# A change to a kernel

A Trainium2 kernel in Tile for eight cores. Each change is traced through the code before it is run; then its result is given, and at the end why.

## The inputs

From the reference program:

~~~python
kernel_name = 'mk_decoder_preln_d1_seqx_r8_41138e'
~~~

The reference program's inputs, by name, type and shape, before any split over the cores:

~~~text
x: bfloat16 [32, 64, 512]
ctx_1024: bfloat16 [32, 64, 128]
mask_SxS2_ff0: bfloat16 [64, 64]
L0_attn_in_proj_w: bfloat16 [18560, 512]
L0_attn_conv_w: bfloat16 [10240, 1, 4]
L0_attn_conv_b: bfloat16 [10240]
L0_attn_dt_bias: bfloat16 [128]
L0_attn_A_log: bfloat16 [128]
L0_attn_D: bfloat16 [128]
L0_attn_norm_w: bfloat16 [8192]
L0_attn_out_w: bfloat16 [512, 8192]
L0_ffn_A: bfloat16 [4, 16, 512]
L0_ffn_B: bfloat16 [4, 512, 16]
L0_ffn_Wr: bfloat16 [4, 512]
~~~

## The kernel

This version passes the check below.

~~~python
import concourse.bass as bass
from concourse import mybir
from concourse.masks import make_identity
AF = mybir.ActivationFunctionType
ALU = mybir.AluOpType
AX = mybir.AxisListType
BF = mybir.dt.bfloat16
F32 = mybir.dt.float32
CORES = ("core_a", "core_b", "hbm")
GROUPS = [list(range(8))]
EPS = 1e-5
def input_shard_spec():
    return {
        "x": (CORES, None, None),
        "ctx_1024": (CORES, None, None),
        "L0_attn_dt_bias": (CORES,),
        "L0_attn_A_log": (CORES,),
        "L0_attn_D": (CORES,),
        "L0_attn_norm_w": (CORES,),
        "L0_attn_out_w": (None, CORES),
    }
def kernel(tc, ins, outs):
    nc = tc.nc
    out = outs[0]
    x_in = ins["x"]
    w_in = ins["L0_attn_in_proj_w"]
    cw_in = ins["L0_attn_conv_w"]
    cb_in = ins["L0_attn_conv_b"]
    V, S, G, T = nc.vector, nc.scalar, nc.gpsimd, nc.tensor
    from contextlib import ExitStack
    with ExitStack() as es:
        cst = es.enter_context(tc.sbuf_pool(name="cst", bufs=1))
        wk = es.enter_context(tc.sbuf_pool(name="wk", bufs=2))
        prt = es.enter_context(tc.sbuf_pool(name="prt", bufs=1))
        raw_es = ExitStack()
        raw = raw_es.enter_context(tc.sbuf_pool(name="raw", bufs=1))
        pp = es.enter_context(tc.psum_pool(name="pp", bufs=2))
        def psA(shape, dt=F32, name="psA"):
            return pp.tile(shape, dt, tag="A", bufs=2, name=name)
        def psS(shape, dt=F32, name="psS"):
            return pp.tile(shape, dt, tag="S", bufs=2, name=name)
        x_raw = cst.tile([128, 2, 512], BF, name="x_raw")
        nc.sync.dma_start(out=x_raw[:], in_=x_in[:, :, :].rearrange("(q s) t c -> (s t) q c", q=2))
        pid = nc.sync.partition_id()
        w_raw = raw.tile([128, 18, 512], BF, name="w_raw")
        wdt_raw = raw.tile([16, 512], BF, name="wdt_raw")
        cw = cst.tile([128, 10, 4], BF, name="cw")
        cbBC = cst.tile([128, 2], BF, name="cbBC")
        ow_raw = raw.tile([128, 4, 1024], BF, name="ow_raw")
        nc.sync.dma_start(out=w_raw[:, 16, :], in_=w_in[bass.ds(pid * 128 + 16384, 128), :])
        nc.sync.dma_start(out=w_raw[:, 17, :], in_=w_in[bass.ds(pid * 128 + 17408, 128), :])
        wx = w_in[bass.ds(pid * 1024 + 8192, 1024), :].rearrange("(c p) h -> p c h", p=128)
        wz = w_in[bass.ds(pid * 1024, 1024), :].rearrange("(c p) h -> p c h", p=128)
        nc.sync.dma_start(out=w_raw[:, 8:12, :], in_=wx[:, 0:4, :])
        nc.sync.dma_start(out=wdt_raw[:], in_=w_in[bass.ds(pid * 16 + 18432, 16), :])
        nc.sync.dma_start(out=w_raw[:, 12:16, :], in_=wx[:, 4:8, :])
        nc.sync.dma_start(out=cw[:, 8, :], in_=cw_in[bass.ds(pid * 128 + 8192, 128), :, :].rearrange("p o k -> p (o k)"))
        nc.sync.dma_start(out=cw[:, 9, :], in_=cw_in[bass.ds(pid * 128 + 9216, 128), :, :].rearrange("p o k -> p (o k)"))
        nc.sync.dma_start(out=cw[:, 0:8, :], in_=cw_in[bass.ds(pid * 1024, 1024), :, :].rearrange("(c p) o k -> p c (o k)", p=128))
        nc.sync.dma_start(out=w_raw[:, 0:8, :], in_=wz)
        nc.sync.dma_start(out=cbBC[:, 0:1], in_=cb_in[bass.ds(pid * 128 + 8192, 128)].unsqueeze(1))
        nc.sync.dma_start(out=cbBC[:, 1:2], in_=cb_in[bass.ds(pid * 128 + 9216, 128)].unsqueeze(1))
        cbx = cst.tile([128, 8, 64], BF, name="cbx")
        V.memset(cbx[:], 0.0)
        for r in range(2):
            nc.sync.dma_start(out=cbx[64 * r:64 * r + 1, :, :],
                              in_=cb_in[bass.ds(pid * 1024, 1024)].rearrange("(c r d) -> r c d", r=2, d=64)[r:r + 1])
        nc.sync.dma_start(out=ow_raw[:], in_=ins["L0_attn_out_w"][:, :].rearrange("(c p) k -> p c k", p=128))
        dtb = cst.tile([128, 16], BF, name="dtb")
        alog = cst.tile([128, 16], BF, name="alog")
        dsk = cst.tile([128, 16], BF, name="dsk")
        for t_, nm in ((alog, "L0_attn_A_log"), (dtb, "L0_attn_dt_bias"), (dsk, "L0_attn_D")):
            S.dma_start(out=t_[:], in_=ins[nm][:].unsqueeze(0).broadcast_to([128, 16]))
        nw = cst.tile([128, 8], BF, name="nw")
        ctxr = cst.tile([128, 4, 128], BF, name="ctxr")
        msk = cst.tile([128, 64], BF, name="msk")
        fa = cst.tile([68, 512], BF, name="fa")
        fb = cst.tile([128, 4, 4, 16], BF, name="fb")
        nc.sync.dma_start(out=nw[:], in_=ins["L0_attn_norm_w"][:].rearrange("(c p) -> p c", p=128))
        for r in range(2):
            nc.sync.dma_start(out=ctxr[64 * r:64 * r + 64], in_=ins["ctx_1024"][:, :, :].rearrange("s t c -> t s c"))
        for r in range(2):
            nc.sync.dma_start(out=msk[64 * r:64 * r + 64], in_=ins["mask_SxS2_ff0"][:, :])
        nc.sync.dma_start(out=fa[0:64, :], in_=ins["L0_ffn_A"][:, :, :].rearrange("e r f -> (e r) f"))
        nc.sync.dma_start(out=fa[64:68, :], in_=ins["L0_ffn_Wr"][:, :])
        for e in range(4):
            nc.sync.dma_start(out=fb[:, :, e, :], in_=ins["L0_ffn_B"][e].rearrange("(c p) r -> p c r", p=128))
        ident = cst.tile([128, 128], BF, name="ident")
        make_identity(nc, ident[:])
        mhalf = cst.tile([128, 1], F32, name="mhalf")
        G.memset(mhalf[:], -0.5)
        trig = cst.tile([128, 128], BF, name="trig")
        G.memset(trig[:], 1.0)
        G.affine_select(out=trig[:], in_=trig[:], pattern=[[-1, 128]], compare_op=ALU.is_gt, fill=0.0, base=0, channel_multiplier=1)
        G.memset(trig[64:128, 0:64], 0.0)
        tri = cst.tile([128, 64], BF, name="tri")
        G.memset(tri[:], 1.0)
        for r in range(2):
            G.affine_select(out=tri[64 * r:64 * r + 64, :], in_=tri[64 * r:64 * r + 64, :], pattern=[[1, 64]],
                            compare_op=ALU.is_ge, fill=0.0, base=0, channel_multiplier=-1)
        onez = cst.tile([128, 64], BF, name="onez")
        G.memset(onez[:], 0.0)
        for r in range(2):
            G.memset(onez[64 * r:64 * r + 1, :], 1.0)
        XP, BP = [], []
        for b in range(1):
            t_ = cst.tile([128, 8, 8, 67], BF, name=f"xp{b}")
            G.memset(t_[:, :, :, 0:3], 0.0)
            XP.append(t_)
            t2 = cst.tile([128, 2, 8, 67], BF, name=f"bp{b}")
            G.memset(t2[:, :, :, 0:3], 0.0)
            BP.append(t2)
        es.enter_context(tc.manual_schedule(engines={mybir.EngineType.PE, mybir.EngineType.Activation, mybir.EngineType.DVE}))
        def ln_stats(src, n=128):
            st = wk.tile([n, 6], F32, tag="ln_st", name="ln_st")
            mv = wk.tile([n, 2], F32, tag="ln_mv", name="ln_mv")
            rs = wk.tile([n, 1], F32, tag="ln_rs", name="ln_rs")
            V.bn_stats(st[:], src)
            V.bn_aggr(mv[:], st[:])
            V.tensor_scalar(rs[:], mv[:, 1:2], EPS, None, op0=ALU.add)
            G.tensor_tensor(rs[:], rs[:], mhalf[0:n, :], op=ALU.pow)
            return mv, rs
        def ln_apply(src, dst, mv, rs):
            V.tensor_scalar(dst, src, mv[:, 0:1], rs[:, 0:1], op0=ALU.subtract, op1=ALU.mult)
        xn = raw.tile([128, 2, 512], BF, name="xn")
        snd = [raw.tile([128, 512], BF, name=f"snd{q}") for q in range(2)]
        xT = [cst.tile([128, 8, 4, 128], BF, name=f"xT{q}") for q in range(2)]
        lst = [ln_stats(x_raw[:, q, :]) for q in range(2)]
        for q in range(2):
            ln_apply(x_raw[:, q, :], xn[:, q, :], *lst[q])
            tp = psA([128, 4, 128], BF, name="tp")
            for k in range(4):
                T.transpose(tp[:, k, :], xn[:, q, 128 * k:128 * k + 128], ident[:])
            V.tensor_copy(snd[q][:], tp[:].rearrange("p k t -> p (k t)"))
            with tc.collective(replica_groups=GROUPS, shared_outs=[xT[q][:]], sems=1) as cc:
                inc = cc.remote_dma_broadcast_einops(
                    xT[q][:].rearrange("p r k t -> p r (k t)"), snd[q][:],
                    remote_sem=cc.sems[0], repeat="R p c -> S p R c")
                cc.wait_inc(cc.sems[0], inc, acquire=[xT[q][:]])
        I2 = cst.tile([128, 64], BF, name="I2")
        V.tensor_tensor(I2[:], ident[:, 0:64], ident[:, 64:128], op=ALU.add)
        I4 = cst.tile([128, 32], BF, name="I4")
        V.tensor_tensor(I4[:], I2[:, 0:32], I2[:, 32:64], op=ALU.add)
        Aneg = cst.tile([128, 16], F32, name="Aneg")
        S.activation(Aneg[:], alog[:], AF.Exp)
        V.tensor_scalar(Aneg[:], Aneg[:], -1.0, None, op0=ALU.mult)
        WT = cst.tile([128, 4, 18, 128], BF, name="WT")
        WdT = cst.tile([128, 4, 16], BF, name="WdT")
        npr = [0]
        def wprep(c):
            tp = pp.tile([128, 4, 128], BF, tag=("A", "E")[npr[0] // 2 % 2], bufs=2, name="tp")
            for k in range(4):
                T.transpose(tp[:, k, :], w_raw[:, c, 128 * k:128 * k + 128], ident[:])
            if npr[0] % 2:
                S.copy(WT[:, :, c, :], tp[:])
            else:
                V.tensor_copy(WT[:, :, c, :], tp[:])
            npr[0] += 1
        for c in (16, 17, 8, 9, 10, 11):
            wprep(c)
        tp = psS([128, 4, 16], BF, name="tpd")
        for k in range(4):
            T.transpose(tp[:, k, :], wdt_raw[:, 128 * k:128 * k + 128], ident[0:16, 0:16])
        V.tensor_copy(WdT[:], tp[:])
        for c in (12, 13, 14, 15):
            wprep(c)
        dts, dAs = [], []
        def dtcalc(pc):
            pd = psS([128, 8, 16], F32, name="pd")
            for t in range(8):
                for k in range(4):
                    T.matmul(pd[:, t, :], xT[pc][:, t, k, :], WdT[:, k, :], start=(k == 0), stop=(k == 3))
            v = wk.tile([128, 8, 16], F32, name="dtv", bufs=1)
            V.tensor_tensor(v[:], pd[:], dtb[:].unsqueeze(1).broadcast_to([128, 8, 16]), op=ALU.add)
            dt = cst.tile([128, 8, 16], F32, name=f"dt{pc}")
            av = wk.tile([128, 8, 16], F32, name="dtav", bufs=1)
            V.scalar_tensor_tensor(av[:], v[:], -1.0, v[:], op0=ALU.mult, op1=ALU.max)
            S.activation(av[:], av[:], AF.Exp, scale=-1.0)
            S.activation(av[:], av[:], AF.Ln, bias=1.0)
            V.scalar_tensor_tensor(dt[:], v[:], 0.0, av[:], op0=ALU.max, op1=ALU.add)
            dA = cst.tile([128, 8, 16], BF, name=f"dA{pc}")
            V.tensor_tensor(dA[:], dt[:], Aneg[:].unsqueeze(1).broadcast_to([128, 8, 16]), op=ALU.mult)
            dts.append(dt)
            dAs.append(dA)
        cwf = cst.tile([128, 2, 4], F32, name="cwf")
        V.tensor_copy(cwf[:], cw[:, 8:10, :])
        cbf = cst.tile([128, 2], F32, name="cbf")
        dgx = cst.tile([128, 4, 8, 64], BF, name="dgx")
        for k in range(4):
            G.tensor_tensor(dgx[:, k], I2[:].unsqueeze(1).broadcast_to([128, 8, 64]),
                            cw[:, 0:8, k].unsqueeze(2).broadcast_to([128, 8, 64]), op=ALU.mult)
        triE = cst.tile([128, 64, 16], BF, name="triE")
        V.tensor_copy(triE[:], tri[:].unsqueeze(2).broadcast_to([128, 64, 16]))
        DI = cst.tile([128, 16, 64], BF, name="DI")
        G.tensor_tensor(DI[:], I2[:].unsqueeze(1).broadcast_to([128, 16, 64]),
                        dsk[:].unsqueeze(2).broadcast_to([128, 16, 64]), op=ALU.mult)
        OWT = cst.tile([128, 8, 4, 128], BF, name="OWT")
        nwf = cst.tile([128, 8], F32, name="nwf")
        def owprep():
            V.tensor_copy(nwf[:], nw[:])
            for c in range(8):
                tp = psS([128, 4, 128], BF, name="tp")
                for k in range(4):
                    T.transpose(tp[:, k, :], ow_raw[:, k, 128 * c:128 * c + 128], ident[:])
                V.tensor_scalar(OWT[:, c], tp[:], nwf[:, c:c + 1], None, op0=ALU.mult)
                yield
        bd = cst.tile([128, 4], BF, name="bd")
        msk4d = cst.tile([128, 64], BF, name="msk4d")
        kT = raw.tile([128, 16, 64], BF, name="kT")
        Kb = cst.tile([128, 16, 4, 64], BF, name="Kb")
        Vb = cst.tile([128, 32, 2, 17], BF, name="Vb")
        fAT = cst.tile([128, 4, 68], BF, name="fAT")
        fBT = cst.tile([64, 4, 128], BF, name="fBT")
        crep = raw.tile([64, 32, 4, 16], BF, name="crep")
        def attn_consts():
            for r in range(2):
                G.memset(bd[64 * r:64 * r + 64, :], 1.0)
                G.affine_select(out=bd[64 * r:64 * r + 64, :], in_=bd[64 * r:64 * r + 64, :], pattern=[[-16, 4]], compare_op=ALU.is_ge, fill=0.0, base=0, channel_multiplier=1)
                G.affine_select(out=bd[64 * r:64 * r + 64, :], in_=bd[64 * r:64 * r + 64, :], pattern=[[16, 4]], compare_op=ALU.is_ge, fill=0.0, base=15, channel_multiplier=-1)
            G.tensor_copy(crep[:], ctxr[0:64].rearrange("p s (g d) -> p (s g) d", d=16).unsqueeze(2).broadcast_to([64, 32, 4, 16]))
            G.memset(Vb[:], 0.0)
            for r in range(2):
                G.tensor_copy(Vb[64 * r:64 * r + 64, :, r, 0:16], ctxr[64 * r:64 * r + 64].rearrange("p s (g d) -> p (s g) d", d=16))
                G.memset(Vb[64 * r:64 * r + 64, :, r, 16:17], 1.0)
            V.tensor_scalar(msk4d[:], msk[:], 4.0, None, op0=ALU.mult)
            yield
            crepf = crep[:].rearrange("p a b d -> p (a b d)")
            for s in range(4):
                tp = psS([128, 4, 64], F32, name="tpk")
                for ct in range(4):
                    o_ = (s * 4 + ct) * 128
                    T.matmul(tp[:, ct, :], crepf[:, o_:o_ + 128], ident[0:64, 0:64], start=True, stop=True)
                V.tensor_copy(kT[:, 4 * s:4 * s + 4, :], tp[:])
                G.tensor_tensor(Kb[:, 4 * s:4 * s + 4], kT[:, 4 * s:4 * s + 4, :].unsqueeze(2).broadcast_to([128, 4, 4, 64]),
                                bd[:].unsqueeze(1).unsqueeze(3).broadcast_to([128, 4, 4, 64]), op=ALU.mult)
                yield
            tp = psS([128, 4, 68], BF, name="tpf")
            for k in range(4):
                T.transpose(tp[:, k, :], fa[:, 128 * k:128 * k + 128], ident[0:68, 0:68])
            V.tensor_copy(fAT[:], tp[:])
            yield
            tp = psS([64, 4, 128], BF, name="tpf2")
            for k in range(4):
                T.transpose(tp[:, k, :], fb[:, k].rearrange("p e r -> p (e r)"), ident[:])
            V.tensor_copy(fBT[:], tp[:])
            yield
        part = [prt.tile([128, 8, 512], BF, name="part0"), None]
        ev = [None, None]
        class Q:
            pass
        def mkq(qi):
            q = Q()
            q.pc, q.hf = qi // 2, qi % 2
            q.xT = xT[q.pc][:, 4 * q.hf:4 * q.hf + 4]
            q.xp, q.bp = XP[0], BP[0]
            q.dt = dts[q.pc][:, 4 * q.hf:4 * q.hf + 4]
            q.dA = dAs[q.pc][:, 4 * q.hf:4 * q.hf + 4]
            q.bc = wk.tile([128, 2, 512], BF, name="bc")
            q.sz = wk.tile([128, 8, 512], BF, name="sz", bufs=1)
            q.xs = wk.tile([128, 4, 1024], BF, name="xs", bufs=1)
            q.L = [None] * 4
            q.xdt = [None] * 4
            q.py = [None] * 4
            q.g = [None] * 4
            return q
        def inproj(q, c):
            ps = psA([128, 512], F32, name="pin")
            for k in range(4):
                T.matmul(ps[:], WT[:, k, c, :], q.xT[:, :, k, :], start=(k == 0), stop=(k == 3))
            return ps
        def do_bc(q):
            for b in range(2):
                ps = inproj(q, 16 + b)
                V.tensor_copy(q.bp[:, b, :, 3:67], ps[:].rearrange("p (s t) -> p s t", t=64))
            q.ac = []
            for b in range(2):
                ac = wk.tile([128, 8, 64], F32, name="bcac", bufs=2)
                V.tensor_scalar(ac[:], q.bp[:, b, :, 0:64], cwf[:, b, 0:1], None, op0=ALU.mult)
                for k in range(1, 4):
                    V.scalar_tensor_tensor(ac[:], q.bp[:, b, :, k:k + 64], cwf[:, b, k:k + 1], ac[:], op0=ALU.mult, op1=ALU.add)
                q.ac.append(ac)
        def do_bcsilu(q):
            for b in range(2):
                S.activation(q.bc[:, b, :], q.ac[b][:].rearrange("p s t -> p (s t)"), AF.Silu, bias=cbf[:, b:b + 1])
        def do_x(q, c):
            ps = inproj(q, 8 + c)
            S.copy(q.xp[:, c, :, 3:67], ps[:].rearrange("p (s t) -> p s t", t=64))
        def do_z(q, c):
            ps = inproj(q, c)
            S.activation(q.sz[:, c, :], ps[:], AF.Silu)
        def do_rh(q, t):
            rh = wk.tile([128, 64, 16], BF, name="rh")
            V.tensor_tensor(rh[:], triE[:], q.dA[:, t].unsqueeze(1).broadcast_to([128, 64, 16]), op=ALU.mult)
            return rh
        def do_e(q, t):
            rh = do_rh(q, t)
            L = wk.tile([128, 16, 64], BF, name="L", bufs=5)
            for e in range(2):
                pe = pp.tile([128, 32, 16], F32, tag="E", bufs=2, name="pe")
                T.matmul(pe[:], trig[:], rh[:, 32 * e:32 * e + 32, :], start=True, stop=True)
                S.activation(L[:, :, 32 * e:32 * e + 32], pe[:].rearrange("p i h -> p h i"), AF.Exp)
            q.L[t] = L
        def do_cb(q, t):
            pcb = psS([128, 64], F32, name="pcb")
            for s in range(2):
                o_ = t * 128 + s * 64
                T.matmul(pcb[64 * s:64 * s + 64, :], q.bc[:, 0, o_:o_ + 64], q.bc[:, 1, o_:o_ + 64], start=True, stop=True)
            cbm = wk.tile([128, 64], BF, name="cbm")
            V.tensor_tensor(cbm[:], pcb[:], tri[:], op=ALU.mult)
            L = q.L[t]
            V.tensor_tensor(L[:], L[:], cbm[:].unsqueeze(1).broadcast_to([128, 16, 64]), op=ALU.mult)
        def do_conv(q, t):
            pc_ = [pp.tile([128, 512], F32, tag=f"cv{r}", bufs=1, name=f"cv{r}") for r in range(2)]
            for s in range(2):
                for r in range(2):
                    T.matmul(pc_[r][64 * s:64 * s + 64, :], onez[64 * r:64 * r + 64, :],
                             cbx[64 * r:64 * r + 64].rearrange("p c d -> p (c d)"), start=True, stop=False, skip_group_check=True)
            for c in range(8):
                for k in range(4):
                    for r in range(2):
                        for s in range(2):
                            T.matmul(pc_[r][64 * s:64 * s + 64, 64 * c:64 * c + 64],
                                     q.xp[64 * r:64 * r + 64, c, 2 * t + s, k:k + 64],
                                     dgx[64 * r:64 * r + 64, k, c, :], start=False, stop=(k == 3), skip_group_check=True)
            for r in range(2):
                S.activation(q.xs[:, t].rearrange("p (c r d) -> p r c d", r=2, d=64)[:, r],
                             pc_[r][:].rearrange("p (c d) -> p c d", d=64), AF.Silu)
            xdt = wk.tile([128, 16, 64], BF, name="xdt")
            V.tensor_tensor(xdt[:], q.xs[:, t].rearrange("p (h d) -> p h d", d=64),
                            q.dt[:, t].unsqueeze(2).broadcast_to([128, 16, 64]), op=ALU.mult)
            q.xdt[t] = xdt
        def do_y(q, t):
            py = [pp.tile([128, 8, 64], F32, tag="E", bufs=2, name="py") for s in range(2)]
            xdt, L = q.xdt[t], q.L[t]
            for c in range(8):
                for kind in range(2):
                    for s in range(2):
                        for r in range(2):
                            h = 2 * c + r
                            sl = slice(64 * s, 64 * s + 64)
                            if kind == 0:
                                T.matmul(py[s][64 * r:64 * r + 64, c, :], xdt[sl, h, :], L[sl, h, :], start=True, stop=False, skip_group_check=True)
                            else:
                                T.matmul(py[s][64 * r:64 * r + 64, c, :], q.xs[sl, t, 64 * h:64 * h + 64], DI[sl, h, :], start=False, stop=True, skip_group_check=True)
            g = wk.tile([128, 8, 128], BF, name="g")
            for s in range(2):
                o_ = t * 128 + s * 64
                V.tensor_tensor(g[:, :, 64 * s:64 * s + 64], py[s][:], q.sz[:, :, o_:o_ + 64], op=ALU.mult)
            q.g[t] = g
        def do_out(q, t):
            g = q.g[t]
            pg = psS([128, 32], F32, name="pg")
            po = psS([128, 512], F32, name="po")
            for c in range(8):
                for j in range(4):
                    T.matmul(pg[32 * j:32 * j + 32, :], g[:, c, 32 * j:32 * j + 32], g[:, c, 32 * j:32 * j + 32],
                             start=(c == 0), stop=(c == 7), tile_position=(0, 32 * j), skip_group_check=True)
            for c in range(8):
                T.matmul(po[:], g[:, c, :], OWT[:, c].rearrange("p k m -> p (k m)"), start=(c == 0), stop=(c == 7))
            dsc = wk.tile([128, 32], BF, name="dsc")
            ss = wk.tile([128, 1], F32, name="ss")
            V.scalar_tensor_tensor(dsc[:], pg[:], 1.0, I4[:], op0=ALU.mult, op1=ALU.mult, accum_out=ss[:])
            V.tensor_scalar(ss[:], ss[:], 1.0 / 1024, EPS, op0=ALU.mult, op1=ALU.add)
            G.tensor_tensor(ss[:], ss[:], mhalf[:], op=ALU.pow)
            S.activation(part[q.pc][:, 4 * q.hf + t, :], po[:], AF.Copy, scale=ss[:, 0:1])
        reds = [None, None]
        def rscat(pc):
            red = wk.tile([128, 512], BF, name="red", bufs=2)
            with tc.collective(replica_groups=GROUPS, shared_outs=[red[:]], shared_ins=[part[pc][:]], sems=1) as cc:
                inc = cc.remote_dma_broadcast_einops(red[:], part[pc][:], remote_sem=cc.sems[0],
                                                     reduce="R p S c -> S p c", op=ALU.add)
                cc.wait_inc(cc.sems[0], inc, acquire=[red[:]], acquire_for_writing=[part[pc][:]])
            reds[pc] = red
        def tail(pc):
            red = reds[pc]
            x1 = wk.tile([128, 512], F32, name="x1", bufs=1)
            V.tensor_tensor(x1[:], red[:], x_raw[:, pc, :], op=ALU.add)
            qn = wk.tile([128, 512], BF, name="qn", bufs=1)
            st = ln_stats(x1[:])
            ln_apply(x1[:], qn[:], *st)
            yield
            tq = psS([128, 4, 128], BF, name="tq")
            for k in range(4):
                T.transpose(tq[:, k, :], qn[:, 128 * k:128 * k + 128], ident[:])
            qT = wk.tile([128, 4, 128], BF, name="qT", bufs=1)
            V.tensor_copy(qT[:], tq[:])
            yield
            x2 = wk.tile([128, 512], F32, name="x2", bufs=1)
            prs = [None] * 4
            pv = [None]
            def av(ct):
                pr = prs[ct]
                tpp = psA([128, 4, 128], BF, name="tpp")
                for j in range(4):
                    T.transpose(tpp[:, j, :], pr[:, 128 * j:128 * j + 128], ident[:])
                pT = wk.tile([128, 4, 128], BF, name="pT")
                S.copy(pT[:], tpp[:])
                return pT
            def av2(ct, pT):
                if ct % 2 == 0:
                    pv[0] = psS([128, 16, 17], F32, name="pv")
                for j in range(4):
                    hp = (ct % 2) * 4 + j
                    gidx = 2 * ct + j // 2
                    for s in range(2):
                        T.matmul(pv[0][64 * s:64 * s + 64, 2 * hp:2 * hp + 2, :], pT[:, j, 64 * s:64 * s + 64],
                                 Vb[:, (2 * pc + s) * 8 + gidx], start=True, stop=True, skip_group_check=True)
                if ct % 2 == 1:
                    b = ct // 2
                    rc = wk.tile([128, 16], F32, name="rc")
                    V.reciprocal(rc[:], pv[0][:, :, 16])
                    ob = wk.tile([128, 16, 16], F32, name="ob", bufs=1)
                    V.tensor_tensor(ob[:], pv[0][:, :, 0:16], rc[:].unsqueeze(2).broadcast_to([128, 16, 16]), op=ALU.mult)
                    V.tensor_tensor(x2[:, 256 * b:256 * b + 256], ob[:].rearrange("p h d -> p (h d)"), x1[:, 256 * b:256 * b + 256], op=ALU.add)
            def sc(ct):
                ps = [pp.tile([128, 4, 64], F32, tag=f"cv{r}", bufs=1, name=f"sc{r}") for r in range(2)]
                for r in range(2):
                    for s in range(2):
                        sl = slice(64 * s, 64 * s + 64)
                        T.matmul(ps[r][sl], ident[64 * r:64 * r + 64, 64 * r:64 * r + 64], msk4d[64 * r:64 * r + 64, :].unsqueeze(1).broadcast_to([64, 4, 64]), start=True, stop=False, skip_group_check=True)
                for r in range(2):
                    for s in range(2):
                        sl = slice(64 * s, 64 * s + 64)
                        T.matmul(ps[r][sl], qT[64 * r:64 * r + 64, ct, sl], Kb[64 * r:64 * r + 64, (2 * pc + s) * 4 + ct], start=False, stop=True, skip_group_check=True)
                mx = wk.tile([128, 8], F32, name="mx")
                sb = wk.tile([128, 8, 64], F32, name="sb", bufs=2)
                for r in range(2):
                    V.tensor_reduce(mx[:, 4 * r:4 * r + 4], ps[r][:], axis=AX.X, op=ALU.max)
                    V.tensor_tensor(sb[:, 4 * r:4 * r + 4], ps[r][:], mx[:, 4 * r:4 * r + 4].unsqueeze(2).broadcast_to([128, 4, 64]), op=ALU.subtract)
                pr = wk.tile([128, 512], BF, name="pr")
                S.activation(pr[:], sb[:].rearrange("p h t -> p (h t)"), AF.Exp, scale=0.25)
                prs[ct] = pr
            sc(0)
            yield
            sc(1)
            yield
            pT0 = av(0)
            yield
            sc(2)
            av2(0, pT0)
            yield
            pT1 = av(1)
            yield
            sc(3)
            av2(1, pT1)
            yield
            pT2 = av(2)
            yield
            av2(2, pT2)
            pT3 = av(3)
            yield
            av2(3, pT3)
            fn = wk.tile([128, 512], BF, name="fn", tag="qn", bufs=1)
            st = ln_stats(x2[:])
            ln_apply(x2[:], fn[:], *st)
            yield
            tq = psS([128, 4, 128], BF, name="tq")
            for k in range(4):
                T.transpose(tq[:, k, :], fn[:, 128 * k:128 * k + 128], ident[:])
            fT = wk.tile([128, 4, 128], BF, name="fT", tag="qT", bufs=1)
            V.tensor_copy(fT[:], tq[:])
            yield
            pm = psS([128, 68], F32, name="pm")
            for k in range(4):
                T.matmul(pm[:], fT[:, k, :], fAT[:, k, :], start=(k == 0), stop=(k == 3))
            lg = wk.tile([128, 8], F32, name="lg")
            V.memset(lg[:], -1e30)
            V.tensor_copy(lg[:, 0:4], pm[:, 64:68])
            m8 = wk.tile([128, 8], F32, name="m8")
            V.max(m8[:], lg[:])
            hs = wk.tile([128, 1], F32, name="hs")
            V.tensor_scalar(hs[:], m8[:, 0:1], m8[:, 1:2], -0.5, op0=ALU.add, op1=ALU.mult)
            th = wk.tile([128, 4], F32, name="th")
            S.activation(th[:], lg[:, 0:4], AF.Tanh, bias=hs[:, 0:1])
            sel = wk.tile([128, 4], F32, name="sel")
            V.tensor_scalar(sel[:], lg[:, 0:4], m8[:, 1:2], 2.0, op0=ALU.is_ge, op1=ALU.mult)
            V.scalar_tensor_tensor(th[:], th[:], 1.0, sel[:], op0=ALU.add, op1=ALU.mult)
            mg = wk.tile([128, 4, 16], BF, name="mg")
            V.tensor_tensor(mg[:], pm[:, 0:64].rearrange("p (e r) -> p e r", r=16), th[:].unsqueeze(2).broadcast_to([128, 4, 16]), op=ALU.mult)
            yield
            tm = psS([64, 128], BF, name="tm")
            T.transpose(tm[:], mg[:].rearrange("p e r -> p (e r)"), ident[:])
            mT = wk.tile([64, 128], BF, name="mT")
            V.tensor_copy(mT[:], tm[:])
            yield
            pdl = psS([128, 512], F32, name="pdl")
            T.matmul(pdl[:], mT[:], fBT[:].rearrange("p k m -> p (k m)"), start=True, stop=True)
            x3 = wk.tile([128, 512], BF, name="x3", bufs=2)
            V.tensor_tensor(x3[:], pdl[:], x2[:], op=ALU.add)
            with tc.collective(replica_groups=GROUPS, shared_outs=[ev[pc][:]], sems=1) as cc:
                inc = cc.remote_dma_broadcast_einops(ev[pc][:], x3[:], remote_sem=cc.sems[0], repeat="R p c -> S p R c")
                cc.wait_inc(cc.sems[0], inc, acquire=[ev[pc][:]])
            o4 = out[:, :, :].rearrange("(r q s) t c -> q (s t) r c", q=2, s=2)
            nc.sync.dma_start(out=o4[pc], in_=ev[pc][:])
        def step(gen, n=1):
            for _ in range(n):
                if gen is not None:
                    next(gen, None)
        def X(q, side=None, yo=None):
            do_bc(q)
            step(yo)
            for c in range(8):
                do_x(q, c)
                step(yo)
                if c % 2 == 1:
                    do_e(q, c // 2)
                step(side)
        def YO(q):
            do_y(q, 3)
            yield
            do_out(q, 2)
            yield
            do_out(q, 3)
            yield
        def Z(q, side=None):
            do_bcsilu(q)
            for c in range(8):
                do_z(q, c)
                if c >= 2 and c < 6:
                    do_cb(q, c - 2)
                step(side)
            do_conv(q, 0)
            do_conv(q, 1)
            do_y(q, 0)
            do_conv(q, 2)
            do_y(q, 1)
            do_out(q, 0)
            do_conv(q, 3)
            do_y(q, 2)
            do_out(q, 1)
        dtcalc(0)
        q0 = mkq(0)
        gw = iter(range(8))
        def wz_gen():
            V.tensor_copy(cbf[:], cbBC[:])
            for c in range(8):
                wprep(c)
                yield
        X(q0, side=wz_gen())
        ow = owprep()
        Z(q0, side=ow)
        step(ow, 9)
        ac = attn_consts()
        dtcalc(1)
        q1 = mkq(1)
        yo = YO(q0)
        X(q1, side=ac, yo=yo)
        step(ac, 9)
        raw_es.close()
        late = es.enter_context(tc.sbuf_pool(name="late", bufs=1, reuse_waits="tile"))
        part[1] = late.tile([128, 8, 512], BF, name="part1")
        for i in range(2):
            ev[i] = late.tile([128, 8, 512], BF, name=f"ev{i}")
        Z(q1)
        q2 = mkq(2)
        yo = YO(q1)
        X(q2, yo=yo)
        rscat(0)
        Z(q2)
        q3 = mkq(3)
        yo = YO(q2)
        tg = tail(0)
        step(tg, 2)
        X(q3, yo=yo, side=tg)
        Z(q3, side=tg)
        step(tg, 20)
        for _ in YO(q3):
            pass
        rscat(1)
        for _ in tail(1):
            pass
~~~

## The check

Each version is built for the chip and then run in the instruction-level simulator with its race detector on. The run must end, and the outputs must be finite and agree with the reference within bounds. A version can fail by a data race, a semaphore race, a deadlock, NaN or inf, wrong values, a read of memory that it has not written, or a refusal by the build. The simulator fills memory that was never written with NaN and refuses most reads of bytes that still belong to an earlier tile. Tile gives a tile its slot at its first write; tiles of one tag take their slots in the order in which the code first writes them, while other ready work may be reordered; a deadlock over slots is found when the kernel is built.

## Change 1, to the kernel above

~~~diff
--- before.py
+++ after.py
@@ -271,14 +271,16 @@
         def do_bc(q):
             for b in range(2):
                 ps = inproj(q, 16 + b)
-                V.tensor_copy(q.bp[:, b, :, 3:67], ps[:].rearrange("p (s t) -> p s t", t=64))
-            q.ac = []
+                S.copy(q.bp[:, b, :, 3:67], ps[:].rearrange("p (s t) -> p s t", t=64))
+            q.ac = [wk.tile([128, 8, 64], F32, name="bcac", bufs=2) for _ in range(2)]
+        def bcconv(q):
             for b in range(2):
-                ac = wk.tile([128, 8, 64], F32, name="bcac", bufs=2)
+                ac = q.ac[b]
                 V.tensor_scalar(ac[:], q.bp[:, b, :, 0:64], cwf[:, b, 0:1], None, op0=ALU.mult)
+                yield
                 for k in range(1, 4):
                     V.scalar_tensor_tensor(ac[:], q.bp[:, b, :, k:k + 64], cwf[:, b, k:k + 1], ac[:], op0=ALU.mult, op1=ALU.add)
-                q.ac.append(ac)
+                    yield
         def do_bcsilu(q):
             for b in range(2):
                 S.activation(q.bc[:, b, :], q.ac[b][:].rearrange("p s t -> p (s t)"), AF.Silu, bias=cbf[:, b:b + 1])
@@ -296,7 +298,7 @@
             rh = do_rh(q, t)
             L = wk.tile([128, 16, 64], BF, name="L", bufs=5)
             for e in range(2):
-                pe = pp.tile([128, 32, 16], F32, tag="E", bufs=2, name="pe")
+                pe = pp.tile([128, 32, 16], F32, tag=f"cv{e}", bufs=1, name="pe")
                 T.matmul(pe[:], trig[:], rh[:, 32 * e:32 * e + 32, :], start=True, stop=True)
                 S.activation(L[:, :, 32 * e:32 * e + 32], pe[:].rearrange("p i h -> p h i"), AF.Exp)
             q.L[t] = L
@@ -310,7 +312,7 @@
             L = q.L[t]
             V.tensor_tensor(L[:], L[:], cbm[:].unsqueeze(1).broadcast_to([128, 16, 64]), op=ALU.mult)
         def do_conv(q, t):
-            pc_ = [pp.tile([128, 512], F32, tag=f"cv{r}", bufs=1, name=f"cv{r}") for r in range(2)]
+            pc_ = [pp.tile([128, 512], F32, tag=(f"cv{r}" if t % 2 == 0 else "E"), bufs=(1 if t % 2 == 0 else 2), name=f"cv{r}") for r in range(2)]
             for s in range(2):
                 for r in range(2):
                     T.matmul(pc_[r][64 * s:64 * s + 64, :], onez[64 * r:64 * r + 64, :],
@@ -496,41 +498,40 @@
             for _ in range(n):
                 if gen is not None:
                     next(gen, None)
-        def X(q, side=None, yo=None):
+        def X(q, fn=None, side=None):
+            fn = list(fn or [])
+            bg = None
+            def f(n=1):
+                for _ in range(n):
+                    if fn:
+                        fn.pop(0)()
+            f()
             do_bc(q)
-            step(yo)
+            bg = bcconv(q)
+            f(2)
             for c in range(8):
                 do_x(q, c)
-                step(yo)
+                step(bg)
+                step(side)
                 if c % 2 == 1:
+                    f(2)
                     do_e(q, c // 2)
-                step(side)
-        def YO(q):
-            do_y(q, 3)
-            yield
-            do_out(q, 2)
-            yield
-            do_out(q, 3)
-            yield
+            f(len(fn))
+            step(bg, 9)
         def Z(q, side=None):
             do_bcsilu(q)
-            for c in range(8):
-                do_z(q, c)
-                if c >= 2 and c < 6:
-                    do_cb(q, c - 2)
+            for t in range(4):
+                do_conv(q, t)
+                do_z(q, 2 * t)
                 step(side)
-            do_conv(q, 0)
-            do_conv(q, 1)
-            do_y(q, 0)
-            do_conv(q, 2)
-            do_y(q, 1)
-            do_out(q, 0)
-            do_conv(q, 3)
-            do_y(q, 2)
-            do_out(q, 1)
+                do_cb(q, t)
+                do_z(q, 2 * t + 1)
+                step(side)
+        def yo(q):
+            Y, O = (lambda t: (lambda: do_y(q, t))), (lambda t: (lambda: do_out(q, t)))
+            return [Y(0), Y(1), O(0), Y(2), O(1), Y(3), O(2), O(3)]
         dtcalc(0)
         q0 = mkq(0)
-        gw = iter(range(8))
         def wz_gen():
             V.tensor_copy(cbf[:], cbBC[:])
             for c in range(8):
@@ -543,8 +544,7 @@
         ac = attn_consts()
         dtcalc(1)
         q1 = mkq(1)
-        yo = YO(q0)
-        X(q1, side=ac, yo=yo)
+        X(q1, fn=yo(q0), side=ac)
         step(ac, 9)
         raw_es.close()
         late = es.enter_context(tc.sbuf_pool(name="late", bufs=1, reuse_waits="tile"))
@@ -553,19 +553,37 @@
             ev[i] = late.tile([128, 8, 512], BF, name=f"ev{i}")
         Z(q1)
         q2 = mkq(2)
-        yo = YO(q1)
-        X(q2, yo=yo)
+        X(q2, fn=yo(q1))
         rscat(0)
         Z(q2)
         q3 = mkq(3)
-        yo = YO(q2)
         tg = tail(0)
-        step(tg, 2)
-        X(q3, yo=yo, side=tg)
-        Z(q3, side=tg)
-        step(tg, 20)
-        for _ in YO(q3):
-            pass
+        X(q3, fn=yo(q2))
+        step(tg, 1)
+        do_bcsilu(q3)
+        do_conv(q3, 0)
+        for c in range(0, 3):
+            do_z(q3, c)
+        do_conv(q3, 1)
+        do_cb(q3, 0)
+        for c in range(3, 6):
+            do_z(q3, c)
+        do_cb(q3, 1)
+        do_conv(q3, 2)
+        do_z(q3, 6)
+        do_z(q3, 7)
+        do_y(q3, 0)
+        do_cb(q3, 2)
+        do_conv(q3, 3)
+        do_y(q3, 1)
+        do_out(q3, 0)
+        do_cb(q3, 3)
+        do_y(q3, 2)
+        do_out(q3, 1)
+        do_y(q3, 3)
+        do_out(q3, 2)
+        do_out(q3, 3)
         rscat(1)
+        step(tg, 30)
         for _ in tail(1):
             pass
~~~

### Trace

1. The diff, in order.
   - `do_bc`: the copy into `q.bp` moves from `V` to `S`. The `bcac` tiles are declared up front, and the DVE conv becomes generator `bcconv`, which yields eight times.
   - `do_e`: `pe` moves from PSUM tag `E` (2 slots) to `cv0`/`cv1` (1 slot each).
   - `do_conv`: odd `t` uses tag `E`, even `t` uses `cv0`/`cv1`.
   - `X`: takes a list `fn` of Y and O calls, plus the background conv.
   - `Z`: now runs `do_conv(t)`, `do_z`, `do_cb(t)`, `do_z` for t = 0..3, with no `do_y` and no `do_out` inside.
   - `yo`: lists all four Y and all four O.
   - Driver: q1 and q2 take `fn=yo(q0)` and `fn=yo(q1)`. q3 takes `yo(q2)` and is then written out by hand. The rest of `tail(0)` runs after `rscat(1)`.

2. `do_bc`. `S.copy` reads PSUM fp32 and writes bf16 SBUF, which ScalarE may do. `bp` has one buffer. Its next overwrite, in the next quarter's `do_bc`, comes after `step(bg, 9)`. In `X`, `step(bg)` runs 8 times inside the loop and the drain follows, so all 8 instructions (2 × (1 + 3)) are emitted before `do_bcsilu`. The two `bcac` tiles fill exactly 2 slots, and those are freed by the two Silu activations of the previous quarter. `cbf` is written by the first step of `wz_gen`, before `do_bcsilu`. This closes.

3. PSUM banks. `A` 2, `S` 2, `E` 2, `cv0` 1, `cv1` 1 make 8 banks, as before. `pe` is [128, 32, 16] fp32, 2 KiB, one bank. In `X(q0)`, `wprep` uses `A` and `E` and `do_e` uses `cv`, and each tile is evacuated by ACT or DVE right after its matmuls. `do_conv(1)` takes both `E` slots, and its Silu frees them. Nothing stuck here by itself.

4. `L` has 5 slots. `X(q1)` runs Y0, Y1, O0, then Y2, O1 before its first `do_e`. So q1's L0 takes slot 5, and q1's L1 takes q0's L0 slot, whose reader Y0 came earlier on PE. That order is sound.

5. `g` and `rh` each have 2 slots. In `yo`, the order is Y0, Y1, O0, Y2, O1, Y3, O2, O3. g2 follows O0, and g3 follows O1. `rh` is consumed by the `pe` matmuls in the same `do_e`. Both close.

6. `sz` and `xs` have one buffer. q1's first write of `xs` is in `Z(q1)`, after `X(q1)` has emitted all of `yo(q0)` through `f(len(fn))`. That closes too.

7. `xdt` is the remaining rotating tile: `xdt = wk.tile([128, 16, 64], BF, name="xdt")`, in a pool with `bufs=2` and no override. Its reader is `do_y`, through `T.matmul(..., xdt[sl, h, :], L[sl, h, :], ...)`. The old `Z` ran conv0, conv1, y0, conv2, y1, conv3, y2, so at most two were live. The new `Z` runs conv 0, 1, 2, 3 with no `do_y`.
   - t=0: xdt0 takes slot 0.
   - t=1: xdt1 takes slot 1.
   - t=2: xdt2 needs slot 0, held until `do_y(q, 0)` on PE has read xdt0.
   - `do_y(q0, 0)` is first emitted by `f()` at the head of `X(q1)`, after all of `Z(q0)`, `step(ow, 9)` and `dtcalc(1)`.

8. Question: can PE reach that `do_y(q0, 0)` while DVE waits at xdt2? PE, Activation and DVE are all in `manual_schedule`, so each of these engines keeps the written order. ScalarE and VectorE queues are strict FIFO and matmuls complete in program order, as the Trainium skill's PSUM page says. So while DVE is held at the xdt2 multiply, nothing later on DVE runs.

   Now PE from t=2 of `Z(q0, side=ow)`. Steps of `ow` before this give tp0..tp3, two per `t`; their `V.tensor_scalar` evacuations precede xdt2 on DVE. pcb0 and pcb1 are also read before xdt2. Both `S` slots can therefore become free. Next:
   - `do_conv(q, 2)`: matmuls into `cv0`/`cv1`; the Silu on ACT runs. DVE stops at xdt2.
   - `do_z(q, 4)`: tag `A`, evacuated by ACT.
   - `step(side)`: `owprep` c=4, tp4 takes one `S` slot. Its evacuation `V.tensor_scalar(OWT[:, c], tp[:], ...)` is behind xdt2.
   - `do_cb(q, 2)`: pcb2 takes the other `S` slot. Its reader `V.tensor_tensor(cbm[:], pcb[:], ...)` is behind xdt2.
   - `do_z(q, 5)`: passes through ACT.
   - `step(side)`: c=5, tp5 needs a third `S` slot. It waits for the evacuation of tp4 on DVE.

   PE stops at tp5. `do_y(q0, 0)` lies behind tp5 on PE, xdt2 waits for `do_y(q0, 0)`, tp4's evacuation waits behind xdt2, and tp5 waits for tp4's slot. The loop is closed: DVE(xdt2) → PE(do_y 0) → PE(tp5) → DVE(tp4 evacuation) → DVE(xdt2).

9. Question: does any freedom break it? The same order can be tested without manual scheduling of `S` slots: tiles of one tag are first written in code order, so tp5 cannot yield its place to a later `S` tile. Hoisting `do_y(q0, 0)` ahead on PE is what the manual schedule forbids. The engine-level order on DVE also places xdt2 before tp4's evacuation, since `do_conv(q, t)` stands first in the loop body. Even past tp5, xdt3 would stand behind `do_y(q0, 1)`. No escape is printed.

10. The other quarters, briefly. `Z(q1)` has no side work: after xdt2 stalls, pcb2 and pcb3 fill the two `S` slots. `conv3` uses `E`, freed by ACT. Then Y0 of `yo(q1)` is the first PE work in `X(q2)`. Its L0 was finished by `do_cb(q, 0)` before xdt2, so PE could pass there. The stall there need not be fatal. The hand-written q3 puts `do_y(q3, 0)` right after conv2 and two `do_z`, and `do_y(q3, 1)` right after conv3, so two `xdt` slots suffice. The fatal case is q0 alone.

11. The late driver. `rscat(1)` stands before the rest of `tail(0)`, but red0's one reader, the `x1` add, comes earlier, in `step(tg, 1)`. `step(tg, 30)` exceeds the generator's yields, so `tail(0)` finishes. The `cv` tiles of `sc` come after all convs. No fault seen.

12. Weighing. The single certain fault is the slot cycle in `Z(q0)`: four `xdt` tiles are written over two slots before any reader, with `owprep` filling tag `S` between. It depends on no timing, and a cycle over slots is found when the kernel is built. No race or wrong value is met before it. The forecast is a deadlock, reported at the build.

Verdict before the run: it deadlocks (chance of passing: 4 in 100).

### Result

The version deadlocked.

~~~text
concourse.bass_interp.DeadlockException: Deadlock detected!
Tile xdt_997 (needed by I-998, InstTensorTensor from kernel.py::331) is waiting for a slot of tag 'xdt' (without tag= or offset=, a tile's tag is its name) of pool 'wk' (bufs=2); all of that tag's slots are held by xdt_660, xdt_829.
Tile tp_1023 (needed by I-1024, InstMatmult from kernel.py::204) is waiting for a slot of tag 'S' of pool 'pp' (bufs=2); all of that tag's slots are held by pcb_1011, tp_1005.
If the tiles on a line above must be live at the same time, raise bufs= for their tag or give some of them another tag.
Core 0, ins I-1010, InstTensorScalarPtr from kernel.py::205 deadlocked waiting for instruction I-998, InstTensorTensor from kernel.py::331 to start in instruction I-1010
Core 0, ins I-1015, InstTensorTensor from kernel.py::311 deadlocked waiting for instruction I-1010, InstTensorScalarPtr from kernel.py::205 to start in instruction I-1015
Core 0, ins I-1016, InstTensorTensor from kernel.py::313 deadlocked waiting for instruction I-1015, InstTensorTensor from kernel.py::311 to complete in instruction I-1016
Core 0, ins I-1025, InstMatmult from kernel.py::204 deadlocked waiting for instruction I-1024, InstMatmult from kernel.py::204 to start in instruction I-1025
Core 0, ins I-1026, InstMatmult from kernel.py::204 deadlocked waiting for instruction I-1025, InstMatmult from kernel.py::204 to start in instruction I-1026
Core 0, ins I-1028, InstTensorScalarPtr from kernel.py::205 deadlocked waiting for instruc
~~~

## Trying a fix

Step 8 found this: xdt_997 (I-998) waits on xdt_660 and xdt_829, I-1010 waits behind it, and tp_1023 waits on pcb_1011 and tp_1005. Four `xdt` tiles are live across `Z`, so the tag needs four slots; moving `do_y` back would undo the change.

~~~diff
--- before.py
+++ after.py
@@ -328,5 +328,5 @@
                 S.activation(q.xs[:, t].rearrange("p (c r d) -> p r c d", r=2, d=64)[:, r],
                              pc_[r][:].rearrange("p (c d) -> p c d", d=64), AF.Silu)
-            xdt = wk.tile([128, 16, 64], BF, name="xdt")
+            xdt = wk.tile([128, 16, 64], BF, name="xdt", bufs=4)
             V.tensor_tensor(xdt[:], q.xs[:, t].rearrange("p (h d) -> p h d", d=64),
                             q.dt[:, t].unsqueeze(2).broadcast_to([128, 16, 64]), op=ALU.mult)
~~~

With four slots, no conv in `Z` waits for a later `do_y`, so DVE reaches the evacuations of tag `S`. The next quarter writes `xdt` only after all of `yo` is emitted. Two more slots of 2 KiB add 4 KiB per partition to roughly 194 KiB, which should stay below about 208 KiB. `g`, `L`, `E` and `S` appear to rotate in order. A hidden fault in the rewritten tail is the remaining risk. Chance of passing: 85 in 100.

The patched version passed the check.

The run confirms that four `xdt` slots end the deadlock, and it showed no second fault; the patched version was not run on a chip. The patch cures the fault and adds no order. It gives up 4 KiB of SBUF per partition and no part of the change. The same line serves every quarter, so `Z(q1)` and `Z(q2)` are mended with it. The SBUF total in the forecast is a hand count.

## Why change 1 failed

The deciding rule comes from code and message: two slots cannot hold four tiles whose readers come later in the fixed engine order. That alone only holds DVE at `xdt2`; it becomes a deadlock because PE, on its way to `do_y(q0, 0)`, needs an `S` slot whose evacuation stands behind `xdt2` on DVE. The passing kernel had the same `bufs=2`, but its `Z` put `do_y(q, 0)` before `do_conv(q, 2)` and `do_y(q, 1)` before `do_conv(q, 3)`. A deadlock over slots is found when the kernel is built, so there is no program.

The trace in hindsight. The forecast was right. Steps 7 and 8 decided it, and they hold.

Two sentences of step 10 are false: "The stall there need not be fatal" and "The fatal case is q0 alone". Its count for q3 holds. In q1 with two `xdt` slots (not run), Y0 frees xdt2, but xdt3 waits for `do_y(q1, 1)`. Its two `py` tiles need both `E` slots, held by Y0's `py`, whose `g` multiply on DVE stands behind xdt3. The same holds for q2. Step 12's "single certain fault", set in `Z(q0)`, repeats this.

The other counts hold: 8 banks, 8 `bcconv` instructions. Step 9 rested on the unprinted workings of `manual_schedule`; the message's order fits it.

To carry over. When a reordering moves the readers of a rotating tile past several of its writers, count the live tiles against `bufs`, then follow each blocked engine's later instructions into the other tags, in every caller of the loop.
